# A change to a kernel

A Trainium2 kernel in Tile. Each change is traced through the code before it is run; then its result is given, and at the end why.

## The inputs

From the reference program:

~~~python
kernel_name = 'mk_flamingo_gated_d1_seqx_r2_6b4097'
~~~

The reference program's inputs, by name, type and shape:

~~~text
x: float32 [16, 224, 512]
ctx_768: float32 [16, 750, 384]
mask_BxS2_bk0: bool [16, 750]
g_xattn: float32 [1]
g_ffn: float32 [1]
L0_xattn_W_q: float32 [512, 512]
L0_xattn_W_k: float32 [384, 512]
L0_xattn_W_v: float32 [384, 512]
L0_xattn_W_o: float32 [512, 512]
L0_xattn_b_o: float32 [512]
L0_ffn_w1: float32 [2048, 512]
L0_ffn_b1: float32 [2048]
L0_ffn_w2: float32 [512, 2048]
L0_ffn_b2: float32 [512]
~~~

## The kernel

This version passes the check below. Parts that the changes do not touch are left out, as marked.

~~~python
from contextlib import ExitStack
import concourse.bass as bass
import concourse.tile as tile
from concourse import mybir
from concourse.masks import make_identity
from concourse._compat import with_exitstack
F32 = mybir.dt.float32
BF16 = mybir.dt.bfloat16
AF = mybir.ActivationFunctionType
ALU = mybir.AluOpType
AX = mybir.AxisListType
HEADS = 8
DH = 64
EPS = 1e-5
FMAX = 3.4028234663852886e38
RND = 12582912.0
GROUP = 4
CAPS = (192,) * 8 + (128,) * 8
F8 = mybir.dt.float8e4
def order_batches(ctx, tc, sh, mask, x, context):
    nc = tc.nc
    P = 128
    B, J = mask.shape
    S = x.shape[1]
    NJ = 6
    TJ = J // NJ
    const = sh.const
    sel = ctx.enter_context(tc.tile_pool(name="sel", bufs=1))
    ps = ctx.enter_context(tc.tile_pool(name="ps_sel", bufs=1, space=bass.MemoryType.PSUM))
    m8 = sel.tile([B, J], mask.dtype, name="m8")
    nc.sync.dma_start(m8, mask)
    m = sel.tile([B, J], BF16, name="m")
    def numbers(tile, pattern, base, step):
        nc.gpsimd.iota(
            tile, pattern=pattern, base=base, channel_multiplier=step, allow_small_or_imprecise_dtypes=True
        )
    number = sel.tile([B, 1], F32, name="number")
    numbers(number, [[0, 1]], 0, 1)
    across = sel.tile([B, B], F32, name="across")
    numbers(across, [[1, B]], 0, 0)
    number_of = sel.tile([B, P], F32, name="number_of")
    numbers(number_of, [[0, P]], 0, 1)
    spread_no = sel.tile([P, 4, 8], F32, name="spread_no")
    start = sel.tile([P, B], F32, name="start")
    numbers(start, [[-S, B]], 0, 0)
    at = sel.tile([P, 4, 8], F32, name="at_token")
    numbers(at, [[7 * P, 4], [P, 8]], 0, 1)
    def spread(dst, src, first, second):
        by4 = src.rearrange("p (g s) -> p g s", s=4)
        first.tensor_copy(
            dst.rearrange("p g (s two) -> p g s two", two=2), by4.unsqueeze(3).to_broadcast([P, 4, 4, 2])
        )
        first.tensor_copy(dst[96:128, :, 1:2], by4[96:128, :, 1:2])
        first.tensor_copy(dst[64:128, :, 3:4], by4[64:128, :, 2:3])
        second.tensor_copy(dst[32:64, :, 5:6], by4[32:64, :, 3:4])
        second.tensor_copy(dst[64:128, :, 5:6], by4[64:128, :, 3:4])
    sh.place = const.tile([P, 256], BF16, name="place")
    sh.place_f = const.tile([P, 320], BF16, name="place_f")
    spread(spread_no, start, nc.gpsimd, nc.gpsimd)
    nc.gpsimd.tensor_tensor(at, at, spread_no, ALU.add)
    tri = sel.tile([TJ, TJ], BF16, name="tri")
# ... lines 62 to 65 left out
    sh.one = one = const.tile([TJ, TJ], BF16, name="one")
    nc.gpsimd.memset(one, 1.0)
    cap = sel.tile([1, B], F32, name="cap")
    nc.gpsimd.memset(cap[:, :8], CAPS[0] + 0.5)
    nc.gpsimd.memset(cap[:, 8:], CAPS[8] + 0.5)
    kept = sel.tile([B, 1], F32, name="kept_of")
# ... lines 72 to 77 left out
    key = sel.tile([B, 1], F32, name="key")
    nc.vector.scalar_tensor_tensor(key, kept, float(B), number, ALU.mult, ALU.add)
    diag = sel.tile([B, B], F32, name="diag")
    nc.vector.tensor_scalar(diag, sh.ident[:B, :B], key, None, ALU.mult)
    pk = ps.tile([B, B], F32, name="pk")
    nc.tensor.matmul(pk, lhsT=sh.ones[:B, :B], rhs=diag, start=True, stop=True)
    above = sel.tile([B, B], F32, name="above")
    nc.vector.tensor_scalar(above, pk, key, None, ALU.is_gt)
    rank = sel.tile([B, 1], F32, name="rank")
    nc.vector.tensor_reduce(rank, above, AX.X, ALU.add)
    perm = sel.tile([B, B], F32, name="perm")
    nc.vector.tensor_scalar(perm, across, rank, None, ALU.is_equal)
    kept_bc = sel.tile([B, P], F32, name="kept_bc")
    nc.vector.tensor_scalar(kept_bc, sh.ones[:B, :], kept, None, ALU.mult)
    perm16 = sel.tile([B, B], BF16, name="perm16")
    nc.gpsimd.tensor_copy(perm16, perm)
    po = ps.tile([P, 2, B], F32, name="po")
    nc.tensor.matmul(po[:, 0, :], lhsT=kept_bc, rhs=perm, start=True, stop=True)
    nc.tensor.matmul(po[:, 1, :], lhsT=number_of, rhs=perm, start=True, stop=True)
    pm = ps.tile([P, NJ, B], F32, name="pm")
    for n in range(NJ):
        nc.tensor.matmul(pm[:TJ, n, :], lhsT=m[:, n * TJ : (n + 1) * TJ], rhs=perm16, start=True, stop=True)
    mT = sel.tile([TJ, NJ, B], BF16, name="mT")
    nc.scalar.copy(mT, pm[:TJ])
    pc = ps.tile([P, NJ, B], F32, name="pc")
    nc.tensor.matmul(pc[:TJ], lhsT=tri, rhs=mT, start=True, stop=False)
    for k in range(1, NJ):
        nc.tensor.matmul(pc[:TJ, k:, :], lhsT=one, rhs=mT[:, : NJ - k, :], start=False, stop=(k == NJ - 1))
    sh.upto = const.tile([TJ, NJ, B], F32, name="upto")
    nc.scalar.copy(sh.upto, pc[:TJ])
    sh.slots = const.tile([P, 2, B], F32, name="slots")
    nc.vector.tensor_copy(sh.slots, po)
    odd = sel.tile([1, 2, B], F32, name="odd")
    nc.vector.tensor_tensor(odd[:, 0, :], sh.slots[0:1, 0, :], cap, ALU.is_gt)
    nc.vector.tensor_scalar(odd[:, 1, :], sh.slots[0:1, 0, :], 0.5, None, ALU.is_lt)
    odds = sel.tile([1, 1], F32, name="odds")
    nc.vector.tensor_reduce(odds, odd, AX.XY, ALU.add)
    n_odd = const.tile([1, 1], mybir.dt.int32, name="n_odd")
    nc.vector.tensor_copy(n_odd, odds)
    sh.first = const.tile([P, B], F32, name="first")
    nc.scalar.activation(sh.first, sh.slots[:, 1, :], AF.Copy, scale=float(J))
    where = sel.tile([P, 4, 8], F32, name="where")
    spread(where, sh.slots[:, 1, :], nc.vector, nc.gpsimd)
    sh.token = const.tile([P, 4, 8], mybir.dt.int32, name="token")
# ... lines 122 to 129 left out
    sh.n_odd = nc.values_load(n_odd[0:1, 0:1], min_val=0, max_val=2 * B)
# ... lines 131 to 133 left out
def flamingo_gated_kernel(
# ... lines 135 to 143 left out
    w_v: bass.AP,
    w_o: bass.AP,
    b_o: bass.AP,
    w1: bass.AP,
# ... lines 148 to 151 left out
):
    nc = tc.nc
    P = 128
    D = x.shape[2]
    C = context.shape[2]
    FF = w1.shape[0]
    ND, NC, NF = D // P, C // P, FF // P
    sh = Shared()
    sh.FF, sh.D = FF, D
    sh.const = const = ctx.enter_context(tc.tile_pool(name="const", bufs=1))
    sh.w1_dram, sh.w2_dram = w1, w2
    sh.ident = const.tile([P, P], F32, name="ident")
    sh.ident16 = const.tile([P, P], BF16, name="ident16")
    sh.ones = const.tile([P, P], F32, name="ones")
    sh.mhalf = const.tile([P, 2], F32, name="mhalf")
    sh.wk = const.tile([P, NC, D], F32, name="wk_sb")
    sh.wv = const.tile([P, NC, D], F32, name="wv_sb")
    sh.wq = const.tile([P, ND, D], F32, name="wq_sb")
    sh.wo = const.tile([P, ND, D], F32, name="wo_sb")
    sh.w1T = const.tile([P, ND, FF], F8, name="w1T")
    sh.w2T = const.tile([P, NF, D], F8, name="w2T")
    sh.bo = const.tile([P, D], F32, name="bo_bc")
    sh.b1 = const.tile([P, FF], F32, name="b1_bc")
    sh.b2 = const.tile([P, D], F32, name="b2_bc")
    sh.tgates = const.tile([P, 2], F32, name="tgates")
    gates = const.tile([P, 2], F32, name="gates")
    nc.gpsimd.memset(sh.ones, 1.0)
    make_identity(nc, sh.ident)
    with ExitStack() as stage:
        order_batches(stage, tc, sh, mask, x, context)
    nc.vector.tensor_copy(sh.ident16, sh.ident)
    nc.gpsimd.memset(sh.mhalf, -0.5)
    nc.sync.dma_start(sh.wq, w_q.rearrange("(c p) i -> p c i", p=P))
    nc.sync.dma_start(sh.wk, w_k.rearrange("(c p) i -> p c i", p=P))
    nc.sync.dma_start(sh.wv, w_v.rearrange("(c p) i -> p c i", p=P))
    nc.sync.dma_start(gates[:, 0:1], g_xattn.partition_broadcast(P))
    nc.sync.dma_start(gates[:, 1:2], g_ffn.partition_broadcast(P))
    nc.scalar.activation(sh.tgates, gates, AF.Tanh)
    def late_loads():
        nc.sync.dma_start(sh.bo, b_o.partition_broadcast(P))
        nc.sync.dma_start(sh.b2, b2.partition_broadcast(P))
        nc.sync.dma_start(sh.wo, w_o.rearrange("(c p) i -> p c i", p=P))
        nc.sync.dma_start(sh.b1, b1.partition_broadcast(P))
    with tc.If(sh.n_odd == 0) as few:
        with ExitStack() as stage:
            compact_path(stage, tc, sh, x, context, out, late_loads)
    with few.Else():
        with ExitStack() as stage:
            late_loads()
            dense_path(stage, tc, sh, x, context, mask, out)
def ternary_weights(tc, sh, gen, evict):
    nc = tc.nc
    P = 128
    FF, D = sh.FF, sh.D
    w1, w2, w1T, w2T, ones, ident16, const = sh.w1_dram, sh.w2_dram, sh.w1T, sh.w2T, sh.ones, sh.ident16, sh.const
    inv_sw = []
    with tc.tile_pool(name="prep", bufs=2) as prep:
        NPC = 4
        W = FF * D // P // NPC
        for wi, wsrc in enumerate((w1, w2)):
            raws = []
            sums = const.tile([P, NPC], F32, name=f"wsums_{wi}")
            for k in range(NPC):
                raw = prep.tile([P, W], F32, tag="raw", name=f"raw_{wi}_{k}", bufs=6)
                rows = wsrc.shape[0] // NPC
                nc.sync.dma_start(
                    raw.rearrange("p (a d) -> p a d", d=wsrc.shape[1]),
                    wsrc[k * rows : (k + 1) * rows, :].rearrange("(a p) d -> p a d", p=P),
                )
                nc.vector.tensor_reduce(
                    sums[:, k : k + 1], raw, AX.X, ALU.add, apply_absolute_value=True
                )
                raws.append(raw)
            tot = const.tile([P, 1], F32, name=f"wtot_{wi}")
            nc.vector.tensor_reduce(tot, sums, AX.X, ALU.add)
            pt = gen([P, 1], F32, f"wtotp_{wi}")
            nc.tensor.matmul(pt, lhsT=ones, rhs=tot, start=True, stop=True)
            mean = const.tile([P, 1], F32, name=f"wmean_{wi}")
            nc.vector.tensor_scalar(mean, pt, 1.0 / (FF * D), 1e-5, ALU.mult, ALU.max)
            sw = const.tile([P, 1], F32, name=f"sw_{wi}")
            nc.vector.reciprocal(sw, mean)
            isw = const.tile([P, 1], F32, name=f"isw_{wi}")
            nc.vector.reciprocal(isw, sw)
            inv_sw.append(isw)
            for k in range(NPC):
                raw = raws[k]
                nc.vector.tensor_scalar(raw, raw, sw, -1.0, ALU.mult, ALU.max)
                nc.vector.tensor_scalar(raw, raw, 1.0, RND, ALU.min, ALU.add)
                wq16 = prep.tile([P, W], BF16, tag="wq16", name=f"wq16_{wi}_{k}")
                nc.scalar.activation(wq16, raw, AF.Copy, bias=-RND)
                if wi == 0:
                    for half in range(2):
                        pt = gen([P, 2, 4, P], BF16, f"w1p_{k}_{half}")
                        for dd in range(2):
                            for a in range(4):
                                at = a * D + (2 * half + dd) * P
                                nc.tensor.transpose(pt[:, dd, a, :], wq16[:, at : at + P], ident16)
                        evict(
                            w1T[:, 2 * half : 2 * half + 2, k * 4 * P : (k + 1) * 4 * P],
                            pt.rearrange("p d a f -> p d (a f)"),
                        )
                else:
                    for half in range(2):
                        pt = gen([P, 8, P], BF16, f"w2p_{k}_{half}")
                        for f in range(8):
                            at = (8 * half + f) * P
                            nc.tensor.transpose(pt[:, f, :], wq16[:, at : at + P], ident16)
                        evict(w2T[:, 8 * half : 8 * half + 8, k * P : (k + 1) * P], pt)
    return inv_sw
def dense_path(ctx, tc, sh, x, context, mask, out):
    nc = tc.nc
    P = 128
    B, S, D = x.shape
    _, J, C = context.shape
    FF = sh.FF
    NQ = 2
    TQ = S // NQ
    NJ = 6
    TJ = J // NJ
    JH = J // 2
    ND = D // P
    NC = C // P
    NF = FF // P
    NP = HEADS // 2
    NB = 512
    ident, ident16, mhalf = sh.ident, sh.ident16, sh.mhalf
    wk_sb, wv_sb, wq_sb, wo_sb, w1T, w2T = sh.wk, sh.wv, sh.wq, sh.wo, sh.w1T, sh.w2T
    bo_bc, b1_bc, b2_bc, tgates = sh.bo, sh.b1, sh.b2, sh.tgates
    bo_bc, b1_bc, b2_bc, tgates = bo_bc[:TQ], b1_bc[:TQ], b2_bc[:TQ], tgates[:TQ]
    pa = ctx.enter_context(tc.tile_pool(name="pa", bufs=1))
    ps_sim = ctx.enter_context(tc.tile_pool(name="ps_sim", bufs=2, space=bass.MemoryType.PSUM))
    ps_gen = ctx.enter_context(tc.tile_pool(name="ps_gen", bufs=3, space=bass.MemoryType.PSUM))
    ps_av = ctx.enter_context(tc.tile_pool(name="ps_av", bufs=1, space=bass.MemoryType.PSUM))
    turn = [0]
    def evict(dst, src):
        turn[0] += 1
        kind = {"saturate": False} if dst.dtype == F8 else {}
        if turn[0] % 2:
            nc.vector.tensor_copy(dst, src, **kind)
        else:
            nc.scalar.copy(dst, src, **kind)
    def gen(shape, dtype, name):
        return ps_gen.tile(shape, dtype, tag="gen", name=name)
    def load_context(b):
        ctx_sb = pa.tile([TJ, NJ, C], F32, tag="ctx", name=f"ctx_{b}")
        nc.sync.dma_start(ctx_sb, context[b].rearrange("(n p) c -> p n c", p=TJ))
        return ctx_sb
    ctx0 = load_context(0)
    live = {}
    def steps_context(b, ctx_sb=None):
        st = live.setdefault(b, {})
        def load():
            st["ctx"] = ctx_sb if ctx_sb is not None else load_context(b)
            st["ctxT"] = pa.tile([P, NC, J], F32, tag="ctxT", name=f"ctxT_{b}")
            st["kT"] = pa.tile([P, NP, J], F32, tag="kv", name=f"kT_{b}", bufs=3)
        def trans(c, h):
            pt = gen([P, JH], F32, f"ctxp_{b}_{c}_{h}")
            for n in range(3):
                nc.tensor.transpose(
                    pt[:, n * TJ : (n + 1) * TJ],
                    st["ctx"][:, 3 * h + n, c * P : (c + 1) * P],
                    ident[:TJ, :TJ],
                )
            evict(st["ctxT"][:, c, h * JH : (h + 1) * JH], pt)
        def keys(p, h):
            pk = gen([P, JH], F32, f"kp_{b}_{p}_{h}")
            for c in range(NC):
                nc.tensor.matmul(
                    pk,
                    lhsT=wk_sb[:, c, p * P : (p + 1) * P],
                    rhs=st["ctxT"][:, c, h * JH : (h + 1) * JH],
                    start=(c == 0),
                    stop=(c == NC - 1),
                )
            evict(st["kT"][:, p, h * JH : (h + 1) * JH], pk)
        steps = [load]
        steps += [lambda c=c, h=h: trans(c, h) for h in range(2) for c in range(NC)]
        steps += [lambda p=p, h=h: keys(p, h) for p in range(NP) for h in range(2)]
        return steps
    def values(b):
        st = live[b]
        v_sb = pa.tile([TJ, NJ, D], F32, tag="kv", name=f"v_{b}", bufs=3)
        for n in range(NJ):
            pv = gen([TJ, D], F32, f"vp_{b}_{n}")
            for c in range(NC):
                nc.tensor.matmul(
                    pv,
                    lhsT=st["ctxT"][:, c, n * TJ : (n + 1) * TJ],
                    rhs=wv_sb[:, c, :],
                    start=(c == 0),
                    stop=(c == NC - 1),
                )
            evict(v_sb[:, n, :], pv)
        st["v"] = v_sb
    for step in steps_context(0, ctx0):
        step()
    values(0)
    inv_sw = ternary_weights(tc, sh, gen, evict)
    pb = ctx.enter_context(tc.tile_pool(name="pb", bufs=1))
    def small(name, n=1):
        return pb.tile([TQ, n], F32, tag=f"s{n}", name=name, bufs=24 if n == 1 else 4)
    def rsqrt_into(dst, src, scale):
        nc.gpsimd.tensor_scalar(dst, src, scale, EPS, ALU.mult, ALU.add)
        nc.gpsimd.tensor_tensor(dst, dst, mhalf[:TQ, 0:1], ALU.pow)
    def layernorm(dst, src, name):
        stats = small(f"bs_{name}", 6)
        nc.vector.bn_stats(stats, src)
        mv = small(f"mv_{name}", 2)
        nc.vector.bn_aggr(mv, stats)
        rstd = small(f"rs_{name}")
        rsqrt_into(rstd, mv[:, 1:2], 1.0)
        nc.vector.tensor_scalar(dst, src, mv[:, 0:1], rstd, ALU.subtract, ALU.mult)
    def row(name):
        return pb.tile([TQ, D], F32, tag="row", name=name, bufs=4)
    def steps_query(b):
        st = live.setdefault(b, {})
        def load():
            st["y"] = []
            for q in range(NQ):
                y = pb.tile([TQ, D], F32, tag="y", name=f"y_{b}_{q}", bufs=2 * GROUP + 2)
                nc.sync.dma_start(y, x[b, q * TQ : (q + 1) * TQ, :])
                st["y"].append(y)
            mb = pb.tile([TQ, J], F32, tag="mask", name=f"mask_{b}", bufs=2)
            nc.gpsimd.dma_start(mb, mask[b].partition_broadcast(TQ))
            nc.gpsimd.tensor_scalar(mb, mb, -1.0, FMAX, ALU.add, ALU.mult)
            st["mask"] = mb
            st["qT"] = pb.tile([P, NP, S], F32, tag="qT", name=f"qT_{b}", bufs=2)
            st["xn"] = []
        def norm(q):
            xn = row(f"xn_{b}_{q}")
            layernorm(xn, st["y"][q], f"x_{b}_{q}")
            st["xn"].append(xn)
        def trans(q):
            if q == 0:
                st["xnT"] = pb.tile([P, ND, S], F32, tag="xnT", name=f"xnT_{b}", bufs=1)
            pt = gen([P, ND, TQ], F32, f"xnp_{b}_{q}")
            for d in range(ND):
                nc.tensor.transpose(
                    pt[:, d, :], st["xn"][q][:, d * P : (d + 1) * P], ident[:TQ, :TQ]
                )
            evict(st["xnT"][:, :, q * TQ : (q + 1) * TQ], pt)
        def query(p):
            pq = gen([P, S], F32, f"qp_{b}_{p}")
            for d in range(ND):
                nc.tensor.matmul(
                    pq,
                    lhsT=wq_sb[:, d, p * P : (p + 1) * P],
                    rhs=st["xnT"][:, d, :],
                    start=(d == 0),
                    stop=(d == ND - 1),
                )
            nc.scalar.mul(st["qT"][:, p, :], pq, DH**-0.5)
        steps = [load]
        steps += [lambda q=q: norm(q) for q in range(NQ)]
        steps += [lambda q=q: trans(q) for q in range(NQ)]
        steps += [lambda p=p: query(p) for p in range(NP)]
        return steps
    def scores(b, q, p):
        st = live[b]
        sims = [
            ps_sim.tile([TQ, 2, NB], F32, tag="sim", name=f"sim_{b}_{q}_{p}_{j}") for j in range(2)
        ]
        for h in range(2):
            for j in range(2):
                nc.tensor.matmul(
                    sims[j][:, h, :JH],
                    lhsT=st["qT"][j * DH : (j + 1) * DH, p, q * TQ : (q + 1) * TQ],
                    rhs=st["kT"][j * DH : (j + 1) * DH, p, h * JH : (h + 1) * JH],
                    start=True,
                    stop=True,
                )
        if p == 0:
            st["sum", q] = pb.tile([TQ, HEADS], F32, tag="sum", name=f"sum_{b}_{q}", bufs=3)
        probs = []
        for j in range(2):
            pr = pb.tile([TQ, J], F32, tag="p", name=f"p_{b}_{q}_{p}_{j}", bufs=4)
            nmax = small(f"nm_{b}_{q}_{p}_{j}")
            nc.vector.tensor_tensor_reduce(
                out=pr.rearrange("t (h k) -> t h k", h=2),
                in0=sims[j][:, :, :JH],
                in1=st["mask"].rearrange("t (h k) -> t h k", h=2),
                scale=-1.0,
                scalar=FMAX,
                op0=ALU.add,
                op1=ALU.min,
                accum_out=nmax,
            )
            h = 2 * p + j
            nc.scalar.activation(
                pr, pr, AF.Exp, bias=nmax, scale=-1.0, accum_out=st["sum", q][:, h : h + 1]
            )
            probs.append(pr)
        return probs
    def weighted(b, q, p, probs):
        st = live[b]
        pT = []
        for g in range(3):
# ... lines 449 to 454 left out
            t = pb.tile([TJ, 4, TQ], F32, tag="pT", name=f"pT_{b}_{q}_{p}_{g}", bufs=4)
            evict(t, pt)
            pT.append(t)
        if p == 0:
            st["av", q] = ps_av.tile([TQ, D], F32, tag="av", name=f"av_{b}_{q}")
# ... lines 460 to 470 left out
        if p == NP - 1:
            rec = pb.tile([TQ, HEADS], F32, tag="sum", name=f"rec_{b}_{q}", bufs=3)
# ... lines 473 to 481 left out
    def project(b, q):
        st = live[b]
# ... lines 484 to 488 left out
        xoT = pb.tile([P, ND, TQ], F32, tag="pT", name=f"xoT_{b}_{q}", bufs=4)
# ... lines 490 to 499 left out
    def quant_scales(src, ss, junk, n, isw, name):
        nc.scalar.activation(junk, src, AF.Square, accum_out=ss)
        amax = small(f"am_{name}")
        nc.vector.tensor_reduce(amax, src, AX.X, ALU.max, apply_absolute_value=True)
        r = small(f"r_{name}")
        rsqrt_into(r, ss, 1.0 / n)
# ... lines 506 to 514 left out
    def ffn_norm(b, q):
        nm = f"{b}_{q}"
        f = {}
        xn = row(f"fx_{nm}")
        layernorm(xn, live[b]["y"][q], f"f_{nm}")
        xq = pb.tile([TQ, D], BF16, tag="xq", name=f"xq_{nm}", bufs=2)
        r, sa, f["c1"] = quant_scales(xn, small(f"ss1_{nm}"), xq, D, inv_sw[0], f"1_{nm}")
        nc.vector.tensor_scalar(xn, xn, r, sa, ALU.mult, ALU.mult)
        nc.vector.tensor_scalar(xq, xn, RND, -RND, ALU.add, ALU.add)
        f["xq"] = xq
        return f
    def ffn_up(b, q, f):
# ... lines 527 to 530 left out
        xqT = pb.tile([P, ND, TQ], BF16, tag="xqT", name=f"xqT_{nm}", bufs=2)
        evict(xqT, pt)
        h = pa.tile([TQ, FF], F32, tag="kv", name=f"h_{nm}", bufs=3)
        for g in range(FF // (2 * NB)):
            ph = ps_sim.tile([TQ, 2, NB], F32, tag="sim", name=f"hp_{nm}_{g}")
            for i in range(2):
                at = (2 * g + i) * NB
                for d in range(ND):
# ... lines 539 to 544 left out
                    )
            cols = slice(2 * g * NB, 2 * (g + 1) * NB)
            nc.vector.scalar_tensor_tensor(
                h[:, cols], ph.rearrange("t i n -> t (i n)"), f["c1"], b1_bc[:, cols], ALU.mult, ALU.add
            )
        nc.scalar.activation(h, h, AF.Gelu)
        hq = pb.tile([TQ, FF], BF16, tag="hq", name=f"hq_{nm}", bufs=2)
# ... lines 552 to 556 left out
    def ffn_down(b, q, f):
        nm = f"{b}_{q}"
        hqT = pb.tile([P, NF, TQ], BF16, tag="hqT", name=f"hqT_{nm}", bufs=1)
        for g in range(NF // 8):
            pt = gen([P, 8, TQ], BF16, f"hqp_{nm}_{g}")
            for i in range(8):
                at = (8 * g + i) * P
                nc.tensor.transpose(pt[:, i, :], f["hq"][:, at : at + P], ident16[:TQ, :TQ])
            evict(hqT[:, 8 * g : 8 * g + 8, :], pt)
        po = gen([TQ, D], F32, f"fp_{nm}")
        for k in range(NF):
# ... lines 568 to 572 left out
        nc.vector.scalar_tensor_tensor(o, o, tgates[:, 1:2], live[b]["y"][q], ALU.mult, ALU.add)
        nc.sync.dma_start(out[b, q * TQ : (q + 1) * TQ, :], o)
    for step in steps_query(0):
        step()
    NU = NQ * NP
    for g0 in range(0, B, GROUP):
        batches = range(g0, g0 + GROUP)
        units = [(b, q, p) for b in batches for q in range(NQ) for p in range(NP)]
        probs = scores(*units[0])
        todo = []
        late = []
        for i, (b, q, p) in enumerate(units):
            if q == 0 and p == 0:
                if "v" not in live[b]:
                    values(b)
                todo = steps_context(b + 1) + steps_query(b + 1) if b + 1 < B else []
            u = q * NP + p
            n = -(-len(todo) // (NU - u))
            for step in todo[:n]:
                step()
            todo = todo[n:]
            after = scores(*units[i + 1]) if i + 1 < len(units) else None
            while late:
                project(*late.pop())
            weighted(b, q, p, probs)
            if p == NP - 1:
                late.append((b, q))
            probs = after
        while late:
            project(*late.pop())
        tiles = [(b, q) for b in batches for q in range(NQ)]
# ... lines 604 to 613 left out
def compact_path(ctx, tc, sh, x, context, out, late_loads):
    nc = tc.nc
    P = 128
    B, S, D = x.shape
    _, J, C = context.shape
    FF = sh.FF
    NQ = 2
    TQ = S // NQ
    NJ = 6
    TJ = J // NJ
    ND = D // P
    NC = C // P
    NF = FF // P
    NP = HEADS // 2
    NB = 512
    NTOK = B * S // P
    RING = 4 * S
# ... lines 631 to 634 left out
    pa = ctx.enter_context(tc.tile_pool(name="pa", bufs=1))
    ps_sim = ctx.enter_context(tc.tile_pool(name="ps_sim", bufs=2, space=bass.MemoryType.PSUM))
    ps_gen = ctx.enter_context(tc.tile_pool(name="ps_gen", bufs=4, space=bass.MemoryType.PSUM))
    load = {"v": 0.0, "s": 0.0}
    def evict(dst, src, cols):
        kind = {"saturate": False} if dst.dtype == F8 else {}
        v, s = 80 + 1.2 * cols, 90 + 1.0 * cols
        if load["v"] + v <= load["s"] + s:
            load["v"] += v
            nc.vector.tensor_copy(dst, src, **kind)
        else:
            load["s"] += s
            nc.scalar.copy(dst, src, **kind)
    def gen(shape, dtype, name):
        return ps_gen.tile(shape, dtype, tag="gen", name=name)
    def wide(shape, dtype, name):
        return ps_sim.tile(shape, dtype, tag="sim", name=name)
    def numbers(tile, pattern, base, step):
        nc.gpsimd.iota(
            tile, pattern=pattern, base=base, channel_multiplier=step, allow_small_or_imprecise_dtypes=True
        )
    def pow_half(dst):
        nc.gpsimd.tensor_tensor(dst, dst, sh.mhalf[:, : dst.shape[1]], ALU.pow)
    def small(name, n=2):
        return pa.tile([P, n], F32, tag=f"s{n}", name=name, bufs=24 if n == 2 else 6)
    def token(t):
        return sh.token[:, t // 7, t % 7 : t % 7 + 1]
    x_rows = x.rearrange("b s d -> (b s) d")
    out_rows = out.rearrange("b s d -> (b s) d")
    def fetch_x(dst, t):
        nc.gpsimd.indirect_dma_start(
            out=dst,
            out_offset=None,
            in_=x_rows,
            in_offset=bass.IndirectOffsetOnAxis(ap=token(t), axis=0),
            bounds_check=B * S - 1,
            oob_is_err=False,
        )
    live = [{} for _ in range(B + 1)]
    kctx = context.rearrange("b j c -> (b j) c")
    def select(s):
        st = live[s]
        nt = 2 if CAPS[s] > P else 1
        ind = pa.tile([TJ, NJ, 256], BF16, tag="ind", name=f"ind_{s}", bufs=1)
        for n in range(NJ):
# ... lines 680 to 693 left out
        keys = pa.tile([P, 2], I32, tag="keys", name=f"keys_{s}", bufs=3)
        nc.vector.tensor_scalar(
            keys[:, :nt], pi[:, :nt], float(J - 1), sh.first[:, s : s + 1], ALU.min, ALU.add
        )
        st["keys"] = keys
        mb = pa.tile([TQ, 320], F32, tag="mask", name=f"mask_{s}", bufs=1)
        nm = 320 if nt > 1 else P
        nc.vector.tensor_scalar(
            mb[:, :nm], sh.place_f[:TQ, :nm], sh.slots[:TQ, 0, s : s + 1], -FMAX, ALU.is_ge, ALU.mult
        )
        st["mask"] = mb
    def gather(s):
        st = live[s]
        nt = 2 if CAPS[s] > P else 1
        kept = pa.tile([P, 2, C], F32, tag="ctx", name=f"ctx_{s}", bufs=2)
        for t in range(nt):
            nc.gpsimd.indirect_dma_start(
                out=kept[:, t, :],
                out_offset=None,
                in_=kctx,
                in_offset=bass.IndirectOffsetOnAxis(ap=st["keys"][:, t : t + 1], axis=0),
                bounds_check=B * J - 1,
                oob_is_err=False,
            )
        st["ctx"] = kept
    v_rest = []
    for i in range(2):
        t = pa.tile([P, NP, 2, DH], F32, name=f"v_rest_{i}")
        nc.vector.memset(t, 0.0)
        v_rest.append(t)
    def context_pieces(s):
        st = live[s]
        cap = CAPS[s]
        nt = 2 if cap > P else 1
        def trans(c0, c1):
            if c0 == 0:
                st["ctxT"] = pa.tile([P, NC, 256], F32, tag="ctxT", name=f"ctxT_{s}", bufs=1)
                st["kT"] = pa.tile([P, NP, 320], F32, tag="kT", name=f"kT_{s}", bufs=2)
                st["v"] = pa.tile([P, D], F32, tag="v", name=f"v_{s}", bufs=2)
            pt = gen([P, c1 - c0, nt * P], F32, f"ctxp_{s}_{c0}")
            for c in range(c0, c1):
                for t in range(nt):
                    nc.tensor.transpose(
                        pt[:, c - c0, t * P : (t + 1) * P], st["ctx"][:, t, c * P : (c + 1) * P], ident
                    )
            evict(st["ctxT"][:, c0:c1, : nt * P], pt, (c1 - c0) * nt * P)
        def keys(p0):
            pk = gen([P, 2, cap], F32, f"kp_{s}_{p0}")
            for p in (p0, p0 + 1):
                for c in range(NC):
                    nc.tensor.matmul(
                        pk[:, p - p0, :],
                        lhsT=sh.wk[:, c, p * P : (p + 1) * P],
                        rhs=st["ctxT"][:, c, :cap],
                        start=(c == 0),
                        stop=(c == NC - 1),
                    )
            evict(st["kT"][:, p0 : p0 + 2, :cap], pk, 2 * cap)
            if cap > P:
                evict(st["kT"][DH:, p0 : p0 + 2, 192:], pk[DH:, :, :P], 2 * P)
        def values(t):
            pv = gen([P, D], F32, f"vp_{s}_{t}")
            for c in range(NC):
                nc.tensor.matmul(
                    pv,
                    lhsT=st["ctxT"][:, c, t * P : (t + 1) * P],
                    rhs=sh.wv[:, c, :],
                    start=(c == 0),
                    stop=(c == NC - 1),
                )
            if t == 0:
                evict(st["v"], pv, D)
            else:
                st["v_rest"] = v_rest[s % 2]
                by = pv.rearrange("p (i j d) -> p i j d", j=2, d=DH)
                for j in range(2):
                    rows = slice(j * DH, (j + 1) * DH)
                    evict(st["v_rest"][rows, :, j, :], by[rows, :, j, :], D // 2)
        pieces = [(0.5 * nt, lambda: trans(0, 2)), (0.3 * nt, lambda: trans(2, 3))]
        pieces += [(0.01 * cap, lambda p=p: keys(p)) for p in (0, 2)]
        pieces += [(2.6, lambda t=t: values(t)) for t in range(nt)]
        return pieces
    normed = {}
    def fetch(i):
        xp = pa.tile([P, 2, D], F32, tag="x", name=f"x_{i}", bufs=3)
        for k in range(2):
            fetch_x(xp[:, k, :], 2 * i + k)
        normed[i] = xp
    def norm(i, ks=(0, 1)):
        xp = normed[i]
        name = f"x{i}_{ks[0]}"
        part = slice(ks[0], ks[-1] + 1)
        mv = small(f"mv_{name}", 4).rearrange("p (k n) -> p k n", k=2)
        for k in ks:
# ... lines 788 to 800 left out
    def norm_first(k):
        xp = normed[0]
        st = small(f"bs_x0_{k}", 6)
        nc.vector.bn_stats(st, xp[:, k, :])
        mv = small(f"mv_x0_{k}", 4)
        nc.vector.bn_aggr(mv[:, :2], st)
        rstd = small(f"rs_x0_{k}")
        nc.vector.tensor_scalar(rstd[:, :1], mv[:, 1:2], EPS, None, ALU.add)
        power = nc.gpsimd.tensor_tensor(rstd[:, :1], rstd[:, :1], sh.mhalf[:, :1], ALU.pow)
        nc.vector.tensor_scalar(xp[:, k, :], xp[:, k, :], mv[:, 0:1], rstd[:, :1], ALU.subtract, ALU.mult)
        return power.ins
    def slot_xnT(s):
        if "xnT" not in live[s]:
            live[s]["xnT"] = pa.tile([P, ND, S], F32, tag="xnT", name=f"xnT_{s}", bufs=2)
        return live[s]["xnT"]
    def turn(t):
# ... lines 817 to 820 left out
        while a < (t + 1) * P:
            s = a // S
            b = min((t + 1) * P, (s + 1) * S)
            evict(
                slot_xnT(s)[:, :, a - s * S : b - s * S],
                pt[:, :, a - t * P : b - t * P],
# ... lines 827 to 829 left out
    def query_pieces(s):
        st = live[s]
        def query(p):
            if p == 0:
                st["qT"] = pa.tile([P, NP, S], F32, tag="qT", name=f"qT_{s}", bufs=2)
            pq = gen([P, 2, S], F32, f"qp_{s}_{p}")
            for i in range(2):
                for d in range(ND):
# ... lines 838 to 843 left out
                    )
            evict(st["qT"][:, p : p + 2, :], pq, 2 * S)
        pieces = [(0.4, lambda t=t: turn(t)) for t in tiles_of(s)]
        pieces += [(3.0, lambda p=p: query(p)) for p in (0, 2)]
        return pieces
    def tiles_of(s):
        return range(-(-s * S // P), -(-(s + 1) * S // P))
    def norm_pieces(s):
        pieces = []
        for t in tiles_of(s):
            if t % 2 == 0:
                pieces.append((0.0, lambda t=t: norm(t // 2)))
                if t // 2 + 2 < NTOK // 2:
                    pieces.append((0.0, lambda t=t: fetch(t // 2 + 2)))
        return pieces
    UNITS = [(q, u) for u in range(2) for q in range(NQ)]
    def scores(s, n):
        st = live[s]
        cap = CAPS[s]
        q, u = UNITS[n]
        sim = wide([TQ, 2, 2, 256], F32, f"sim_{s}_{n}")
        begin = P if cap > P else 0
        for i in range(2):
            p = 2 * u + i
            for j in range(2):
                nc.tensor.matmul(
                    sim[:, j, i, :cap],
                    lhsT=st["qT"][j * DH : (j + 1) * DH, p, q * TQ : (q + 1) * TQ],
                    rhs=st["kT"][j * DH : (j + 1) * DH, p, j * begin : j * begin + cap],
                    start=True,
                    stop=True,
                )
        probs = pa.tile([TQ, 4, 192], F32, tag="p", name=f"p_{s}_{n}", bufs=3)
        total = small(f"sum_{s}_{n}", 4)
        for i in range(2):
            for j in range(2):
                h = 2 * i + j
                nmax = pa.tile([TQ, 1], F32, tag="nm", name=f"nm_{s}_{n}_{h}", bufs=12)
                nc.vector.tensor_tensor_reduce(
                    out=probs[:, h, :cap],
                    in0=sim[:, j, i, :cap],
                    in1=st["mask"][:, j * begin : j * begin + cap],
                    scale=-(DH**-0.5),
                    scalar=FMAX,
                    op0=ALU.add,
                    op1=ALU.min,
                    accum_out=nmax,
                )
                nc.scalar.activation(
                    probs[:, h, :cap],
                    probs[:, h, :cap],
                    AF.Exp,
                    bias=nmax,
                    scale=-1.0,
                    accum_out=total[:TQ, h : h + 1],
                )
        rec = small(f"rec_{s}_{n}", 4)
        nc.vector.reciprocal(rec[:TQ], total[:TQ])
        nc.gpsimd.tensor_tensor(
            probs[:, :, :cap],
            probs[:, :, :cap],
            rec[:TQ].unsqueeze(2).to_broadcast([TQ, 4, cap]),
            ALU.mult,
        )
        load["v"] += 4 * (150 + 1.05 * cap + 83) + 150
        load["s"] += 4 * (250 + 0.96 * cap + 187)
        st["p", n] = probs
    def turn_probs(s, n):
        st = live[s]
        q, u = UNITS[n]
        cols = slice(q * TQ, (q + 1) * TQ)
        probs = st.pop(("p", n))
        if n == 0:
            st["pT"] = pa.tile([P, 12, S], F32, tag="pT", name=f"pT_{s}", bufs=1)
        pt = gen([P, 4, TQ], F32, f"ptp_{s}_{n}")
        for h in range(4):
            c = CAPS[s] - P if h % 2 else 0
            nc.tensor.transpose(pt[:, h, :], probs[:, h, c : c + P], ident[:TQ, :TQ])
        evict(st["pT"][:, 4 * u : 4 * u + 4, cols], pt, 4 * TQ)
        if CAPS[s] > P:
            pt = gen([P, 2, TQ], F32, f"ptr_{s}_{n}")
            for i in range(2):
                c = 2 * i * 192 + P
                nc.tensor.transpose(
                    pt[:, i, :], probs.rearrange("t h k -> t (h k)")[:, c : c + P], ident[:TQ, :TQ]
                )
            evict(st["pT"][:, 8 + 2 * u : 10 + 2 * u, cols], pt, 2 * TQ)
    xoT = pa.tile([P, NP, RING], F32, name="xoT")
    def weighted(s):
        st = live[s]
        rest = CAPS[s] > P
        av = wide([P, 2, NB], F32, f"av_{s}")
        by = av[:, :, : 2 * S].rearrange("p a (i q) -> p a i q", i=2)
        for a in range(2):
            for i in range(2):
                p = 2 * a + i
                for j in range(2):
                    nc.tensor.matmul(
                        by[j * DH : (j + 1) * DH, a, i, :],
                        lhsT=st["v"][:, (2 * p + j) * DH : (2 * p + j + 1) * DH],
                        rhs=st["pT"][:, 2 * p + j, :],
                        start=(i == 0),
                        stop=(not rest and i == 1),
                    )
        if rest:
            for a in range(2):
                for i in range(2):
                    p = 2 * a + i
                    nc.tensor.matmul(
                        by[:, a, i, :],
                        lhsT=st["v_rest"][:, p].rearrange("p j d -> p (j d)"),
                        rhs=st["pT"][:, 8 + p, :],
                        start=False,
                        stop=(i == 1),
                    )
        at = (s % 4) * S
        for a in range(2):
            evict(xoT[:, 2 * a : 2 * a + 2, at : at + S], by[:, a], 2 * S)
    def attention_pieces(s):
        a = 4.0 if CAPS[s] > P else 2.6
        t = 0.8 if CAPS[s] > P else 0.5
        c = 1.4 if CAPS[s] > P else 1.0
        def both(n):
            scores(s, n)
            scores(s, n + 1)
        def wait():
            pass
        pieces = [(3.0, wait)]
        pieces += [(t, lambda n=n: turn_probs(s, n)) for n in (0, 1)]
        pieces += [(c, lambda: both(2)), (3.0, wait)]
# ... lines 974 to 978 left out
    def residual(i):
        f = pairs[i] = {}
        f["y"] = y = late["rows"].tile([P, 2, D], F32, tag="y", name=f"y_{i}", bufs=3)
        for k in range(2):
            fetch_x(y[:, k, :], 2 * i + k)
        for k in range(2):
            nc.gpsimd.tensor_tensor(y[:, k, :], y[:, k, :], sh.bo, ALU.add)
    def project(i, k):
        y = pairs[i]["y"]
        at = (2 * i + k) * P % RING
        po = gen([P, D], F32, f"op_{i}_{k}")
        for d in range(ND):
            nc.tensor.matmul(
                po, lhsT=xoT[:, d, at : at + P], rhs=sh.wo[:, d, :], start=(d == 0), stop=(d == ND - 1)
            )
        nc.vector.scalar_tensor_tensor(y[:, k, :], po, sh.tgates[:, 0:1], y[:, k, :], ALU.mult, ALU.add)
        load["v"] += 700
    def quantiser(amax, part, least, name):
        k = small(f"k_{name}")
        nc.vector.tensor_scalar(k[:, part], amax[:, part], least, 1.0 / 127.0, ALU.max, ALU.mult)
        nc.vector.reciprocal(k[:, part], k[:, part])
        load["v"] += 300
        return k
    def unquantiser(amax, r, part, isw, name):
        c = small(f"c_{name}")
        nc.gpsimd.tensor_tensor(c[:, part], amax[:, part], r[:, part], ALU.mult)
        nc.gpsimd.tensor_scalar(c[:, part], c[:, part], 1e-5, None, ALU.max)
        nc.gpsimd.tensor_scalar(c[:, part], c[:, part], isw, None, ALU.mult)
        return c
    def normalise(i, ks=(0, 1)):
        f = pairs[i]
        y = f["y"]
        name = f"{i}_{ks[0]}"
        part = slice(ks[0], ks[-1] + 1)
        mv = small(f"mv_y{name}", 4).rearrange("p (k n) -> p k n", k=2)
        if ks[0] == 0:
            f["fx"] = late["rows"].tile([P, 2, D], F32, tag="hq", name=f"fx_{i}", bufs=3)
            f["xq"] = pa.tile([P, 2, D], BF16, tag="xq", name=f"xq_{i}", bufs=3)
            f["xqT"] = pa.tile([P, 2 * ND, P], BF16, tag="xq", name=f"xqT_{i}", bufs=3)
# ... lines 1018 to 1023 left out
        amax = small(f"a1_{name}")
        nc.vector.tensor_reduce(amax[:, part], fx[:, part, :], AX.X, ALU.max, apply_absolute_value=True)
        scale = quantiser(amax, part, 1e-5 * EPS, f"1_{name}")
        for k in ks:
            nc.vector.tensor_scalar(xq.bitcast(I16)[:, k, :], fx[:, k, :], scale[:, k : k + 1], None, ALU.mult)
        nc.vector.tensor_copy(xq[:, part, :], xq.bitcast(I16)[:, part, :])
        nc.sync.dma_start_transpose(
            out=xqT[:, ks[0] * ND : (ks[-1] + 1) * ND, :], in_=xq[:, part, :].rearrange("p n d -> p (n d)")
        )
# ... lines 1033 to 1040 left out
    def up(i, k, g):
        f = pairs[i]
        if g == 0:
            f["h", k] = pa.tile([P, FF], F32, tag="h", name=f"h_{i}_{k}", bufs=2)
        h = f["h", k]
        ph = wide([P, 2, NB], F32, f"hp_{i}_{k}_{g}")
        for n in range(2):
            at = (2 * g + n) * NB
            for d in range(ND):
# ... lines 1050 to 1055 left out
                )
        cols = slice(2 * g * NB, 2 * (g + 1) * NB)
        nc.vector.scalar_tensor_tensor(
            h[:, cols], ph.rearrange("t i n -> t (i n)"), f["c1", k], sh.b1[:, cols], ALU.mult, ALU.add
        )
        load["v"] += 1280
    def gelu(i, ks=(0, 1)):
        f = pairs[i]
        name = f"{i}_{ks[0]}"
        part = slice(ks[0], ks[-1] + 1)
        ss = small(f"ss_{name}")
        amax = small(f"a2_{name}")
        for k in ks:
            nc.scalar.activation(f["h", k], f["h", k], AF.Gelu)
        for k in ks:
            h = f["h", k]
            nc.vector.tensor_reduce(amax[:, k : k + 1], h, AX.X, ALU.max, apply_absolute_value=True)
            scale = quantiser(amax, slice(k, k + 1), 1e-5 * EPS**0.5, f"2_{i}_{k}")
            hq = late["rows"].tile([P, FF], BF16, tag="hq", name=f"hq_{i}_{k}", bufs=3)
            nc.vector.tensor_scalar(hq.bitcast(I16), h, scale[:, k : k + 1], None, ALU.mult)
            nc.vector.tensor_copy(hq, hq.bitcast(I16))
            f["hqT", k] = hqT = late["rows"].tile([P, NF, P], BF16, tag="hqT", name=f"hqT_{i}_{k}", bufs=2)
            nc.sync.dma_start_transpose(out=hqT, in_=hq)
        for k in ks:
            sq = late["rows"].tile([P, FF], BF16, tag="hq", name=f"sq_{i}_{k}", bufs=3)
# ... lines 1081 to 1089 left out
    def down(i, k):
# ... lines 1091 to 1099 left out
        nc.gpsimd.indirect_dma_start(
# ... lines 1101 to 1104 left out
            bounds_check=B * S - 1,
            oob_is_err=False,
        )
    NPAIR = NTOK // 2
    def up_pieces(i):
        p = [(1.8, lambda k=k, g=g: up(i, k, g)) for k in range(2) for g in range(2)]
        return p + [(0.0, lambda: gelu(i))]
    def down_pieces(i):
        return [(3.5, lambda k=k: down(i, k)) for k in range(2)]
    def project_pieces(i):
        p = [(3.5, lambda k=k: project(i, k)) for k in range(2)]
        return p + [(0.0, lambda: normalise(i))]
    W = 1024
    NPC = FF * D // P // W
    sh.isw = [None, None]
    raws = {}
    weight_sums = []
    def load_weights(wi, c):
        raws[wi, c] = raw = late["raw"].tile([P, W], F32, tag="raw", name=f"raw_{wi}_{c}", bufs=NPC)
        if wi == 0 and c == 0:
            nc.scalar.copy(raw[0:1, 0:1], live[0]["ctx"][0:1, 0, 0:1])
        if wi == 0:
            return nc.sync.dma_start(
                raw.rearrange("p (a d) -> p a d", d=D),
                sh.w1_dram[c * 2 * P : (c + 1) * 2 * P, :].rearrange("(a p) d -> p a d", p=P),
            ).ins
        at = c % 2 * W
        return nc.sync.dma_start(raw, sh.w2_dram[c // 2 * P : (c // 2 + 1) * P, at : at + W]).ins
    def sum_weights(wi, c):
        if c == 0:
            weight_sums.append(pa.tile([P, NPC], F32, name=f"wsums_{wi}"))
        if c == 1:
            late["junk"] = pa.tile([P, FF], F32, tag="h", name=f"junk_{wi}", bufs=2)
        raw = raws[wi, c]
        if c % 2 == 0:
            nc.vector.tensor_reduce(
                weight_sums[wi][:, c : c + 1], raw, AX.X, ALU.add, apply_absolute_value=True
            )
        else:
            nc.scalar.activation(late["junk"][:, :W], raw, AF.Abs, accum_out=weight_sums[wi][:, c : c + 1])
    weight_scale = [None, None]
    def scale_weights(wi):
        tot = small(f"wtot_{wi}")
        nc.vector.tensor_reduce(tot[:, 0:1], weight_sums[wi], AX.X, ALU.add)
        pt = gen([P, 1], F32, f"wtotp_{wi}")
        nc.tensor.matmul(pt, lhsT=sh.ones, rhs=tot[:, 0:1], start=True, stop=True)
        mean = small(f"wmean_{wi}")
        nc.vector.tensor_scalar(mean[:, 0:1], pt, 1.0 / (FF * D), 1e-5, ALU.mult, ALU.max)
        sw = pa.tile([P, 1], F32, name=f"sw_{wi}")
        nc.vector.reciprocal(sw, mean[:, 0:1])
        isw = pa.tile([P, 1], F32, name=f"isw_{wi}")
        nc.vector.reciprocal(isw, sw)
        if wi == 0:
            nc.vector.tensor_scalar(isw, isw, 1.0 / 127.0, None, ALU.mult)
        else:
            nc.vector.tensor_scalar(isw, isw, sh.tgates[:, 1:2], 1.0 / 127.0, ALU.mult, ALU.mult)
        weight_scale[wi] = sw
        sh.isw[wi] = isw
    quantised = {}
    def round_weights(wi, c):
        raw = raws.pop((wi, c))
        quantised[wi, c] = w16 = pa.tile([P, W], BF16, tag="xq", name=f"w16_{wi}_{c}", bufs=3)
        nc.vector.tensor_scalar(raw, raw, weight_scale[wi], 1.0, ALU.mult, ALU.min)
        nc.vector.tensor_scalar(w16.bitcast(I16), raw, -1.0, None, ALU.max)
        nc.vector.tensor_copy(w16, w16.bitcast(I16))
        load["v"] += 1700
    def turn_weights(wi, c):
        w16 = quantised.pop((wi, c))
        pt = gen([P, 8, P], BF16, f"wp_{wi}_{c}")
        if wi == 0:
            for d in range(ND):
                for a in range(2):
                    at = a * D + d * P
                    nc.tensor.transpose(pt[:, 2 * d + a, :], w16[:, at : at + P], ident16)
            evict(w1T[:, :, c * 2 * P : (c + 1) * 2 * P], pt.rearrange("p (d a) f -> p d (a f)", d=ND), 8 * P)
        else:
            for f in range(8):
                nc.tensor.transpose(pt[:, f, :], w16[:, f * P : (f + 1) * P], ident16)
            f = c % 2 * 8
            evict(w2T[:, f : f + 8, c // 2 * P : (c // 2 + 1) * P], pt, 8 * P)
    def weight_pieces(wi):
        p = []
# ... lines 1187 to 1198 left out
    def merge(*streams):
# ... lines 1200 to 1202 left out
        pos = [0] * len(streams)
        while True:
            left = [n for n in range(len(streams)) if pos[n] < len(streams[n])]
            if not left:
# ... lines 1207 to 1212 left out
    def weave(a, b):
        outl = []
        ia = ib = 0
        while ia < len(a) or ib < len(b):
            if ib >= len(b) or (ia < len(a) and ia * len(b) <= ib * len(a)):
                outl.append(a[ia])
                ia += 1
            else:
                outl.append(b[ib])
                ib += 1
        return outl
# ... lines 1224 to 1232 left out
    late["stage"] = ExitStack()
    late["raw"] = late["stage"].enter_context(tc.tile_pool(name="raw", bufs=1))
    with tc.issue_after(load_weights(0, 0)):
        for c in range(1, NPC):
            load_weights(0, c)
    for piece in query_pieces(0) + context_pieces(0):
        piece[1]()
    for _, piece in norm_pieces(1):
        piece()
    select(2)
    for c in range(NPC):
        sum_weights(0, c)
    scale_weights(0)
    for dst in (sh.wo[0:1, 0, 0:1], sh.bo[0:1, 0:1], sh.b1[0:1, 0:1], sh.b2[0:1, 0:1]):
        nc.scalar.copy(dst, weight_sums[0][0:1, NPC - 1 : NPC])
    late_loads()
    scores(0, 0)
    scores(0, 1)
    begun = 0
    for s in range(B):
        other = norm_pieces(s + 2) if s + 2 < B else []
        if s + 2 < B:
            other.append((0.0, lambda s=s: gather(s + 2)))
        if s + 3 < B:
            other.append((0.0, lambda s=s: select(s + 3)))
        if s + 1 < B:
            other += weave(context_pieces(s + 1), query_pieces(s + 1))
        flow = []
        if s < 2:
            flow = weight_pieces(s)
        elif 256 * (begun + 1) <= S * s:
# ... lines 1264 to 1267 left out
            begun += 1
            flow.append((0.0, lambda i=i: residual(i)))
            flow += project_pieces(i)
            if i >= 2:
# ... lines 1272 to 1275 left out
        if s == 1:
            late["stage"].close()
            late["rows"] = ctx.enter_context(tc.tile_pool(name="rows", bufs=1))
# ... lines 1279 to 1281 left out
    while begun < NPAIR + 2:
# ... lines 1283 to 1285 left out
        if i < NPAIR:
            a.append((0.0, lambda i=i: residual(i)))
            a += project_pieces(i)
        b = down_pieces(i - 2) if i - 2 < NPAIR else []
        c = up_pieces(i - 1) if i - 1 < NPAIR else []
        for _, piece in a + weave(c, b):
            piece()
_INS = [
# ... lines 1294 to 1297 left out
_OUTS = [((16, 224, 512), "float32")]
def kernel(**inputs):
# ... lines 1300 to 1303 left out
    from concourse.bass_utils import run_bass_kernel_spmd as _run
    nc = _bacc.Bacc("TRN2", target_bir_lowering=False, num_devices=1)
    arrays, args = {}, []
    for name in _INS:
        a = _np.ascontiguousarray(inputs[name])
        arrays[f"in_{name}_dram"] = a
        args.append(nc.dram_tensor(f"in_{name}_dram", a.shape, _mybir.dt.from_np(a.dtype), kind="ExternalInput").ap())
    for i, (shape, dtype) in enumerate(_OUTS):
        dt = _mybir.dt.from_np(_np.dtype(dtype))
        args.append(nc.dram_tensor(f"out_{i}_dram", shape, dt, kind="ExternalOutput").ap())
# ... lines 1314 to 1319 left out
~~~

## The check

Each version is built for the chip and then run in the instruction-level simulator with its race detector on. The run must end, and the outputs must be finite and agree with the reference within bounds. A version can fail by a data race, a semaphore race, a deadlock, NaN or inf, wrong values, a read of memory that it has not written, or a refusal by the build. The simulator fills memory that was never written with NaN and refuses most reads of bytes that still belong to an earlier tile. Tile gives a tile its slot at its first write; tiles of one tag take their slots in the order in which the code first writes them, while other ready work may be reordered; a deadlock over slots is found when the kernel is built. The race detector takes semaphore waits and drains, with what follows from them, as order. Queue order serves between TensorE's matmuls and transposes, except in the row-tile case below; on another engine it does not order a compute instruction's write after an earlier compute instruction's read, whatever the distance. It also counts as data races, when nothing orders them, two engines on one PSUM bank and 32-partition quadrant, reads included; two matmuls from different row tiles of one tiling mode into one bank and quadrant; and two Pool instructions in which different Q7 cores both read or both write the same 16 partitions, the cores being counted from each operand's start partition. A wait on an engine's compute instruction covers its earlier compute instructions. Most reads of SBUF or PSUM bytes last written under another tensor's name are refused, padding included.

## Change 1, to the kernel above

~~~diff
--- before.py
+++ after.py
@@ -187,17 +187,24 @@
     nc.sync.dma_start(gates[:, 0:1], g_xattn.partition_broadcast(P))
     nc.sync.dma_start(gates[:, 1:2], g_ffn.partition_broadcast(P))
     nc.scalar.activation(sh.tgates, gates, AF.Tanh)
-    def late_loads():
+    def late_loads(crossed):
         nc.sync.dma_start(sh.bo, b_o.partition_broadcast(P))
         nc.sync.dma_start(sh.b2, b2.partition_broadcast(P))
-        nc.sync.dma_start(sh.wo, w_o.rearrange("(c p) i -> p c i", p=P))
+        by = w_o.rearrange("(c p) i -> p c i", p=P)
+        if crossed:
+            h = P // 2
+            nc.sync.dma_start(sh.wo[:, 0:2, :], by[:, 0:2, :])
+            nc.sync.dma_start(sh.wo[:h, 2:4, :], by[h:, 2:4, :])
+            nc.sync.dma_start(sh.wo[h:, 2:4, :], by[:h, 2:4, :])
+        else:
+            nc.sync.dma_start(sh.wo, by)
         nc.sync.dma_start(sh.b1, b1.partition_broadcast(P))
     with tc.If(sh.n_odd == 0) as few:
         with ExitStack() as stage:
             compact_path(stage, tc, sh, x, context, out, late_loads)
     with few.Else():
         with ExitStack() as stage:
-            late_loads()
+            late_loads(False)
             dense_path(stage, tc, sh, x, context, mask, out)
 def ternary_weights(tc, sh, gen, evict):
     nc = tc.nc
@@ -716,11 +723,6 @@
                 oob_is_err=False,
             )
         st["ctx"] = kept
-    v_rest = []
-    for i in range(2):
-        t = pa.tile([P, NP, 2, DH], F32, name=f"v_rest_{i}")
-        nc.vector.memset(t, 0.0)
-        v_rest.append(t)
     def context_pieces(s):
         st = live[s]
         cap = CAPS[s]
@@ -764,11 +766,11 @@
             if t == 0:
                 evict(st["v"], pv, D)
             else:
-                st["v_rest"] = v_rest[s % 2]
+                st["v_rest"] = pa.tile([P, NP, DH], F32, tag="v_rest", name=f"v_rest_{s}", bufs=2)
                 by = pv.rearrange("p (i j d) -> p i j d", j=2, d=DH)
                 for j in range(2):
                     rows = slice(j * DH, (j + 1) * DH)
-                    evict(st["v_rest"][rows, :, j, :], by[rows, :, j, :], D // 2)
+                    evict(st["v_rest"][rows], by[rows, :, j, :], D // 2)
         pieces = [(0.5 * nt, lambda: trans(0, 2)), (0.3 * nt, lambda: trans(2, 3))]
         pieces += [(0.01 * cap, lambda p=p: keys(p)) for p in (0, 2)]
         pieces += [(2.6, lambda t=t: values(t)) for t in range(nt)]
@@ -938,24 +940,28 @@
             for i in range(2):
                 p = 2 * a + i
                 for j in range(2):
+                    rows = slice((a ^ j) * DH, ((a ^ j) + 1) * DH)
                     nc.tensor.matmul(
-                        by[j * DH : (j + 1) * DH, a, i, :],
+                        by[rows, a, i, :],
                         lhsT=st["v"][:, (2 * p + j) * DH : (2 * p + j + 1) * DH],
                         rhs=st["pT"][:, 2 * p + j, :],
                         start=(i == 0),
                         stop=(not rest and i == 1),
                     )
         if rest:
-            for a in range(2):
-                for i in range(2):
+            for i in range(2):
+                for a in range(2):
                     p = 2 * a + i
-                    nc.tensor.matmul(
-                        by[:, a, i, :],
-                        lhsT=st["v_rest"][:, p].rearrange("p j d -> p (j d)"),
-                        rhs=st["pT"][:, 8 + p, :],
-                        start=False,
-                        stop=(i == 1),
-                    )
+                    for j in range(2):
+                        keys = slice(j * DH, (j + 1) * DH)
+                        rows = slice((a ^ j) * DH, ((a ^ j) + 1) * DH)
+                        nc.tensor.matmul(
+                            by[rows, a, i, :],
+                            lhsT=st["v_rest"][keys, p, :],
+                            rhs=st["pT"][keys, 8 + p, :],
+                            start=False,
+                            stop=(i == 1),
+                        )
         at = (s % 4) * S
         for a in range(2):
             evict(xoT[:, 2 * a : 2 * a + 2, at : at + S], by[:, a], 2 * S)
@@ -1245,7 +1251,7 @@
     scale_weights(0)
     for dst in (sh.wo[0:1, 0, 0:1], sh.bo[0:1, 0:1], sh.b1[0:1, 0:1], sh.b2[0:1, 0:1]):
         nc.scalar.copy(dst, weight_sums[0][0:1, NPC - 1 : NPC])
-    late_loads()
+    late_loads(True)
     scores(0, 0)
     scores(0, 1)
     begun = 0
~~~

### Trace

1. The hunks.
- `late_loads(crossed)`: three DMAs fill `sh.wo` with partition halves of chunks 2:4 swapped; the dense path passes False.
- The two zeroed `v_rest_{i}` tiles and their memsets go.
- `v_rest` becomes a tagged tile `[P, NP, DH]`, `bufs=2`, written per half.
- `weighted`: output rows become `(a ^ j)`; the rest pass becomes 8 matmuls with K=64 into PSUM tile `av`.
- The compact path calls `late_loads(True)`.

2. Sizes. S=224, D=512, TQ=112, NP=4, DH=64, ND=4. `av` is `[128, 2, 512]` fp32, so `av[:, a]` is one 2 KiB bank per a. `by[:, a, i, :]` is columns i·224 to i·224+223 of that bank. Call the banks 0 and 1. `rest` holds for s=0..7 (cap 192).

3. Does the crossed load match the crossed rows? Pair p=2a+i lands in `xoT[:, p]`. For a=0 the rows are j, unchanged. For a=1 (p=2,3), head 2p+j lands in half 1^j, so the upper half holds head 2p and the lower holds head 2p+1. `project` contracts `xoT[:, d]` with `sh.wo[:, d, :]` by partition. `sh.wo[:h, 2:4] <- by[h:, 2:4]` puts rows d·128+64.. (head 2d+1) on partitions 0..63, and `sh.wo[h:, 2:4] <- by[:h, 2:4]` puts head 2d on 64..127. The swap agrees for d=2,3. The swap also applies to s≥8, because `rows` in the first loop does not depend on `rest`. The three destinations are disjoint and cover all of `sh.wo`; the partition range is dim 0 in each.

4. The earlier write `nc.scalar.copy(dst, ...)` to `sh.wo[0:1, 0, 0:1]` overlaps only the first DMA, and Tile orders that write after write. The other two DMAs can start earlier, into bytes of `const` that nothing traced before them in the compact path touches. Only timing moves.

5. Is `v_rest` fully written before it is read? `values(1)` evicts `st["v_rest"][0:64]` from `by[0:64, :, 0, :]` and `[64:128]` from `by[64:128, :, 1, :]`, each `[64, 4, 64]` on both sides. Together they cover the tile. The reads are `[keys, p, :]` for j=0,1 and p=0..3, all inside it. The removed zeros filled the off-diagonal blocks `[rows j, :, 1-j, :]`, and no new operand names such a block. The memsets ordered only the first evictions into the old tiles.

6. Slots of tag `v_rest`. Tiles for s=0..7 are written in order. `v_rest_{s+1}` is written in trip s, and `v_rest_s` is read by `weighted(s)`, so two are live. The call of `weighted` in `attention_pieces` is left out. Tag `v` has the same lifetime, written in `values(0)` and read in `weighted`, with `bufs=2`; slot s%2 was also the old reuse distance. Space falls from 2×2 KiB to 2×1 KiB per partition.

7. Values of the rest matmuls. The old block-diagonal product gave output half j = `v_rest[half j, p, j].T @ pT[half j, 8+p]`. The new matmul for j computes exactly that term with K=64, and adds it to rows `a ^ j`, the rows the first loop used for head 2p+j. The arithmetic agrees.

8. Written-bits. The Trainium skill, "PSUM — Partial Sum Buffer", states that a first matmul clears the bits of the whole bank on the quadrants it writes, and that later ones overwrite where clear and add where set. Bank 1: (i=0, j=0) has `start=True` on rows 64..127, quadrants 2-3; (i=0, j=1) has it on rows 0..63, quadrants 0-1. The i=1 matmuls find columns 224..447 clear and overwrite. All rest matmuls have `start=False` and find the bits set, so they add. Bank 0 is the mirror image. No group clears another.

9. Legality of the new operands. `lhsT` and `rhs` both start at partition j·64, fp32 in SBUF, 64×64 and 64×224. The output starts at PSUM partition (a^j)·64. The Trainium skill, "TensorE: Matmul & The Clock Gate", states that the row tile follows the operands' start partition and the column tile the output's start, at 0/32/64/96. Positions (0,0), (64,64), (0,64), (64,0) all satisfy that.

10. Row tiles against banks in the rest pass, in issue order:
- i=0, a=0, j=0: row tile 0, bank 0, partitions 0..63
- i=0, a=0, j=1: row tile 64, bank 0, partitions 64..127
- i=0, a=1, j=0: row tile 0, bank 1, partitions 64..127
- i=0, a=1, j=1: row tile 64, bank 1, partitions 0..63
- i=1 repeats the four on columns 224..447.

Do two different row tiles write one bank and quadrant within one `av`? Bank 0 quadrants 0-1 get row tile 0 only, quadrants 2-3 row tile 64 only. Bank 1 quadrants 2-3 get row tile 0 only, quadrants 0-1 row tile 64 only. The check counts bank and quadrant together, so no pair meets it. The crossing itself is not needed for this; what closes it is that `rows` depends on j and a alone.

11. Neighbours before. The first loop has K=128, M=64 into the same bytes: a different tiling mode from 64×64, starting at row 0. The rest matmul with `keys` 64..127 accumulates onto bytes written by a matmul whose operands start at partition 0. The check limits the row-tile rule to one tiling mode, which leaves this pair to queue order; the TensorE page named in step 9 has matmuls starting and ending in program order. The Trainium skill does not say how a full-height matmul is counted against a half-height one. A full-height matmul occupies rows 64..127 of the array as well. This pair stays the open risk.

12. Neighbours across tiles of tag `sim` (2 slots of 2 banks, shared by `scores`, `up`, `weighted`). `scores` writes `sim[:, j, i, :cap]` from row tile j·64 into bank j, with K=64, M=112. A following `av` in that slot puts row tile 64 into bank 0. Is that ordered? `av` gets the slot after release of `sim`, whose readers are the `tensor_tensor_reduce` instructions; these wait on the score matmuls, and the first write of `av` waits on them. In the other direction, the evictions `evict(xoT[...], by[:, a], 2 * S)` wait on the rest matmuls into each bank, and the next tile in that slot waits on them. Both directions pass through semaphore waits.

13. The evictions read `by[:, a]`, all 128 partitions and 448 columns, every one written in the first loop. One engine reads each bank, after the last matmul to it. `xoT` gets the same shape as before.

14. Dense path. `late_loads(False)` issues the original single DMA, and the dense projection is untouched.

15. Weighing. Values, coverage, slots, written-bits and tile positions all close. The riskiest new access is `nc.tensor.matmul(by[rows, a, i, :], lhsT=st["v_rest"][keys, p, :], ...)` from row tile 64. Among the 64×64 matmuls it is closed by `rows = slice((a ^ j) * DH, ((a ^ j) + 1) * DH)`, which gives each bank and quadrant a single row tile. Against the K=128 matmuls it rests on the differing tiling mode; if the detector counts that pair, a data race follows. The forecast is a pass, with that race as the next most likely result.

Verdict before the run: it passes the check (chance of passing: 70 in 100).

### Result

The version passed the check.

## Why change 1 passed

A near version failed with a data race:

~~~text
PsumBankConflict: PSUM bank conflict (core 0): PE WRITE(av_0_853) and the earlier PE WRITE(av_0_853) both use PSUM bank 0, partitions 64-95, and nothing orders them: the earlier instruction is PE instruction #363 and engine PE is only synchronized with PE instructions through #328. PSUM collision: two Tensor Engine matmuls from different row tiles (stationary operands at SBUF partitions 64 and 0, tiling mode 64x64) write the same PSUM bank quadrant (partitions 64-127 and 64-127) without ordering. The PE array runs different row tiles of one tiling mode concurrently; on trn2 this is NRT error 1004 (PSUM_COLLISION) at 4 or more fp32 columns per matmul and silently wrong sums at 1-2 columns.
[cut]
~~~

From that version to this one:

~~~diff
--- before.py
+++ after.py
@@ -194,7 +194,7 @@
         if crossed:
             h = P // 2
-            nc.sync.dma_start(sh.wo[:, 0::2, :], by[:, 0::2, :])
-            nc.sync.dma_start(sh.wo[:h, 1::2, :], by[h:, 1::2, :])
-            nc.sync.dma_start(sh.wo[h:, 1::2, :], by[:h, 1::2, :])
+            nc.sync.dma_start(sh.wo[:, 0:2, :], by[:, 0:2, :])
+            nc.sync.dma_start(sh.wo[:h, 2:4, :], by[h:, 2:4, :])
+            nc.sync.dma_start(sh.wo[h:, 2:4, :], by[:h, 2:4, :])
         else:
             nc.sync.dma_start(sh.wo, by)
@@ -941,5 +941,5 @@
                 p = 2 * a + i
                 for j in range(2):
-                    rows = slice((i ^ j) * DH, ((i ^ j) + 1) * DH)
+                    rows = slice((a ^ j) * DH, ((a ^ j) + 1) * DH)
                     nc.tensor.matmul(
                         by[rows, a, i, :],
@@ -950,10 +950,10 @@
                     )
         if rest:
-            for a in range(2):
-                for i in range(2):
+            for i in range(2):
+                for a in range(2):
                     p = 2 * a + i
                     for j in range(2):
                         keys = slice(j * DH, (j + 1) * DH)
-                        rows = slice((i ^ j) * DH, ((i ^ j) + 1) * DH)
+                        rows = slice((a ^ j) * DH, ((a ^ j) + 1) * DH)
                         nc.tensor.matmul(
                             by[rows, a, i, :],
~~~

The deciding rule comes from the message: two matmuls from different row tiles of one tiling mode may not write one PSUM bank and quadrant on queue order alone. The rest pass of `weighted` now runs 64x64 matmuls whose row tile follows `keys` (0 or 64), while `a` picks the bank. `rows = slice((a ^ j) * DH, ((a ^ j) + 1) * DH)` does not depend on `i`, so each half of each bank has one row tile.

The near version used `i ^ j`. For a=0, (i=0, j=1) wrote partitions 64-127 from row tile 64, then (i=1, j=0) wrote partitions 64-127 from row tile 0. That is likely the message's pair: bank 0, operands at 64 and 0, #363 the earlier. The columns differ (0-223, 224-447), which does not help. The loop swap alone leaves that pair unordered (not run).

The Trainium skill, "PSUM — Partial Sum Buffer", reports the measured collision per bank and quadrant, like the message, but also quotes AWS that different row tiles cannot access the same bank at once. The passing version puts row tiles 0 and 64 back to back in one bank on different quadrants; on a chip that is not run.

The trace in hindsight. The forecast was right. Step 10 decided it: its table gives each bank half one row tile, the property the near version lacked. Step 5 is false in "ordered only the first evictions": the old rest matmuls also read the zeroed blocks through `st["v_rest"][:, p]`, so they depended on the memsets too. Step 6 rested on the left-out call of `weighted`. Step 4's "can start earlier" was a guess about Tile's tracking. The result settles step 11's doubt for the detector, which raised nothing between the K=128 and 64x64 matmuls; it settles nothing about the chip. Step 10's uncrossed variant is not run.

To carry over. When one full-height matmul is split into K=64 matmuls with operands at partitions 0 and 64, tabulate row tile, bank and output partitions over every loop index. Check that no bank and quadrant of the tile receives both row tiles from these K=64 matmuls on queue order alone, even on disjoint columns.
